# Routed and shared FFN: double-buffered row gathers with a staging copy, and the high half of the hidden activations moved from the Vector to the Scalar engine

A Trainium2 kernel in raw Bass, reviewed for correctness before it was run.

## The reference

~~~python
import numpy as np
import jax
import jax.numpy as jnp
def _softmax(x, axis=-1):
    return jax.nn.softmax(x, axis=axis)
def _gelu(x):
    return jax.nn.gelu(x, approximate=True)
def _silu(x):
    return jax.nn.silu(x)
def _sigmoid(x):
    return jax.nn.sigmoid(x)
def _layernorm(x, axis=-1, eps=1e-05):
    m = jnp.mean(x, axis=axis, keepdims=True)
    v = jnp.var(x, axis=axis, keepdims=True)
    return (x - m) / jnp.sqrt(v + eps)
def _scatter_add(tgt, idx, src, axis=0):
    return tgt.at[idx].add(src)
def _segment_sum(src, seg, n):
    return jax.ops.segment_sum(src, seg, n)
kernel_name = 'mk_gnn_ffn_d1_gnn_r8_fff848'
def setup_inputs(seed: int=0):
    np.random.seed(seed)
    _w = jnp.asarray
    def _rec_inputs():
        import jax
        import jax.numpy as jnp
        _gk = jax.random.key(seed)
        x = -0.0002117 + 1 * jax.random.normal(jax.random.fold_in(_gk, 1), (6250, 512), jnp.float32)
        _s = jax.random.randint(jax.random.fold_in(_gk, 2), (50000,), 0, 6250, jnp.int32)
        _d = jax.random.randint(jax.random.fold_in(_gk, 3), (50000,), 0, 6250, jnp.int32)
        _loop = jnp.arange(6250, dtype=jnp.int32)
        src = jnp.concatenate([_s, _d, _loop])
        dst = jnp.concatenate([_d, _s, _loop])
        _o = jnp.argsort(dst, stable=True)
        src = src[_o]
        dst = dst[_o]
        return (x, src, dst)
    x, src, dst = _rec_inputs()
    def _L0_gnn_setup():
        import jax, jax.numpy as jnp
        import numpy as np
        N = 6250
        E = 100000
        D = 512
        def _gcn_conv(x, edge_index, W, b):
            n = x.shape[0]
            xw = x @ W.T
            loop = jnp.arange(n, dtype=edge_index.dtype)
            row = jnp.concatenate([edge_index[0], loop])
            col = jnp.concatenate([edge_index[1], loop])
            deg = jax.ops.segment_sum(jnp.ones_like(row, dtype=xw.dtype), col, num_segments=n)
            dinv = jnp.where(deg > 0, jax.lax.rsqrt(deg), 0.0)
            norm = dinv[row] * dinv[col]
            msgs = norm[:, None] * xw[row]
            out = jax.ops.segment_sum(msgs, col, num_segments=n)
            return out + b
        def _batch_norm(h, gamma, beta, eps=1e-05):
            mean = jnp.mean(h, axis=0)
            var = jnp.var(h, axis=0)
            return (h - mean) * jax.lax.rsqrt(var + eps) * gamma + beta
        key = jax.random.key(seed)
        k1, k2, k3, k4, k5, k6 = jax.random.split(key, 6)
        x = jax.random.normal(k1, (N, D), dtype=jnp.float32)
        edge_index = jax.random.randint(k2, (2, E), 0, N, dtype=jnp.int64)
        W = jax.random.normal(k3, (D, D), dtype=jnp.float32) * (1.0 / np.sqrt(D))
        b = jnp.zeros((D,), dtype=jnp.float32)
        gamma = jnp.ones((D,), dtype=jnp.float32)
        beta = jnp.zeros((D,), dtype=jnp.float32)
        return {'x': x, 'edge_index': edge_index, 'W': W, 'b': b, 'gamma': gamma, 'beta': beta}
    _L0_gnn_all = _L0_gnn_setup()
    _L0_gnn_in = {k: v for k, v in _L0_gnn_all.items() if k in ('W', 'b', 'gamma', 'beta')}
    del _L0_gnn_all
    def _L0_ffn_setup():
        import jax, jax.numpy as jnp
        import numpy as np
        H = 512
        F = 256
        E = 16
        SHARED = 2
        TOP_K = 4
        B, S = (2, 256)
        def _mlp(x, w1, b1, w2, b2):
            return jax.nn.gelu(x @ w1 + b1, approximate=False) @ w2 + b2
        key = jax.random.key(seed)
        ks = jax.random.split(key, 10)
        sc = 0.02
        return {'hidden_states': jax.random.normal(ks[0], (B, S, H), dtype=jnp.float32), 'gate_w': jax.random.normal(ks[1], (E, H), dtype=jnp.float32) * sc, 're_w1': jax.random.normal(ks[2], (E, H, F), dtype=jnp.float32) * sc, 're_b1': jnp.zeros((E, F), dtype=jnp.float32), 're_w2': jax.random.normal(ks[3], (E, F, H), dtype=jnp.float32) * sc, 're_b2': jnp.zeros((E, H), dtype=jnp.float32), 'se_w1': jax.random.normal(ks[4], (SHARED, H, F), dtype=jnp.float32) * sc, 'se_b1': jnp.zeros((SHARED, F), dtype=jnp.float32), 'se_w2': jax.random.normal(ks[5], (SHARED, F, H), dtype=jnp.float32) * sc, 'se_b2': jnp.zeros((SHARED, H), dtype=jnp.float32)}
    _L0_ffn_all = _L0_ffn_setup()
    _L0_ffn_in = {k: v for k, v in _L0_ffn_all.items() if k in ('gate_w', 're_w1', 're_b1', 're_w2', 're_b2', 'se_w1', 'se_b1', 'se_w2', 'se_b2')}
    del _L0_ffn_all
    return {'x': x, 'src': src, 'dst': dst, 'L0_gnn_W': _L0_gnn_in['W'], 'L0_gnn_b': _L0_gnn_in['b'], 'L0_gnn_gamma': _L0_gnn_in['gamma'], 'L0_gnn_beta': _L0_gnn_in['beta'], 'L0_ffn_gate_w': _L0_ffn_in['gate_w'], 'L0_ffn_re_w1': _L0_ffn_in['re_w1'], 'L0_ffn_re_b1': _L0_ffn_in['re_b1'], 'L0_ffn_re_w2': _L0_ffn_in['re_w2'], 'L0_ffn_re_b2': _L0_ffn_in['re_b2'], 'L0_ffn_se_w1': _L0_ffn_in['se_w1'], 'L0_ffn_se_b1': _L0_ffn_in['se_b1'], 'L0_ffn_se_w2': _L0_ffn_in['se_w2'], 'L0_ffn_se_b2': _L0_ffn_in['se_b2']}
def reference(x, src, dst, L0_gnn_W, L0_gnn_b, L0_gnn_gamma, L0_gnn_beta, L0_ffn_gate_w, L0_ffn_re_w1, L0_ffn_re_b1, L0_ffn_re_w2, L0_ffn_re_b2, L0_ffn_se_w1, L0_ffn_se_b1, L0_ffn_se_w2, L0_ffn_se_b2):
    import jax
    import jax.numpy as jnp
    def _L0_gnn_ref(x, edge_index, W, b, gamma, beta):
        import jax, jax.numpy as jnp
        import numpy as np
        N = 6250
        E = 100000
        D = 512
        def _gcn_conv(x, edge_index, W, b):
            n = x.shape[0]
            xw = x @ W.T
            loop = jnp.arange(n, dtype=edge_index.dtype)
            row = jnp.concatenate([edge_index[0], loop])
            col = jnp.concatenate([edge_index[1], loop])
            deg = jax.ops.segment_sum(jnp.ones_like(row, dtype=xw.dtype), col, num_segments=n)
            dinv = jnp.where(deg > 0, jax.lax.rsqrt(deg), 0.0)
            norm = dinv[row] * dinv[col]
            msgs = norm[:, None] * xw[row]
            out = jax.ops.segment_sum(msgs, col, num_segments=n)
            return out + b
        def _batch_norm(h, gamma, beta, eps=1e-05):
            mean = jnp.mean(h, axis=0)
            var = jnp.var(h, axis=0)
            return (h - mean) * jax.lax.rsqrt(var + eps) * gamma + beta
        identity = x
        h = _gcn_conv(x, edge_index, W, b)
        h = _batch_norm(h, gamma, beta)
        h = jax.nn.gelu(h, approximate=False)
        return h + identity
    def _L0_ffn_ref(hidden_states, gate_w, re_w1, re_b1, re_w2, re_b2, se_w1, se_b1, se_w2, se_b2):
        import jax, jax.numpy as jnp
        import numpy as np
        H = 512
        F = 256
        E = 16
        SHARED = 2
        TOP_K = 4
        B, S = (2, 256)
        def _mlp(x, w1, b1, w2, b2):
            return jax.nn.gelu(x @ w1 + b1, approximate=False) @ w2 + b2
        b, s, h = hidden_states.shape
        x = hidden_states.reshape(-1, h)
        gate_probs = jax.nn.softmax(x @ gate_w.T, axis=-1)
        top_v, top_i = jax.lax.top_k(gate_probs, TOP_K)
        top_v = jax.nn.softmax(top_v, axis=-1)
        combine = jnp.einsum('tk,tke->te', top_v, jax.nn.one_hot(top_i, E, dtype=x.dtype))
        routed = jnp.zeros_like(x)
        for e in range(E):
            routed = routed + combine[:, e:e + 1] * _mlp(x, re_w1[e], re_b1[e], re_w2[e], re_b2[e])
        shared = jnp.zeros_like(x)
        for j in range(SHARED):
            shared = shared + _mlp(x, se_w1[j], se_b1[j], se_w2[j], se_b2[j])
        shared = shared / SHARED
        return (routed + shared).reshape(b, s, h)
    edge_index = jnp.stack([src, dst])
    x = x + _L0_gnn_ref(_layernorm(x, axis=-1), edge_index, L0_gnn_W, L0_gnn_b, L0_gnn_gamma, L0_gnn_beta)
    x = x + _L0_ffn_ref(_layernorm(x, axis=-1)[None], L0_ffn_gate_w, L0_ffn_re_w1, L0_ffn_re_b1, L0_ffn_re_w2, L0_ffn_re_b2, L0_ffn_se_w1, L0_ffn_se_b1, L0_ffn_se_w2, L0_ffn_se_b2)[0]
    return x
_drawn_inputs = setup_inputs
def setup_inputs(seed=0):
    import zlib
    import numpy as np
    out = dict(_drawn_inputs(seed))
    spreads = {'L0_gnn_b': (0.0, 0.8),
     'L0_gnn_gamma': (1.0, 0.2),
     'L0_gnn_beta': (0.0, 0.1),
     'L0_ffn_re_b1': (0.0, 0.8),
     'L0_ffn_re_b2': (0.0, 0.336),
     'L0_ffn_se_b1': (0.0, 0.8),
     'L0_ffn_se_b2': (0.0, 0.1)}
    factors = {'L0_ffn_re_w1': 3.01, 'L0_ffn_re_w2': 2.817}
    for name, (base, spread) in spreads.items():
        noise = np.random.default_rng([zlib.crc32(name.encode()), seed]).standard_normal(out[name].shape)
        drawn = base * np.exp(spread * noise) if base else spread * noise
        out[name] = jnp.asarray(drawn.astype(out[name].dtype))
    for name, factor in factors.items():
        out[name] = (out[name] * factor).astype(out[name].dtype)
    return out
~~~

## The kernel before

This version passed the check below.

Parts that the change does not touch are left out, as marked.

~~~python
from contextlib import ExitStack
import concourse.bass as bass
from concourse import mybir
F32 = mybir.dt.float32
F16 = mybir.dt.float16
I32 = mybir.dt.int32
ALU = mybir.AluOpType
ACT = mybir.ActivationFunctionType
AX = mybir.AxisListType
P = 128
N = 6250
D = 512
KD = D // P
T = -(-N // P)
NP = T * P
LAST = N - (T - 1) * P
EDGES = 106250
CHUNKS = -(-EDGES // P)
RING = 16
PACK = 2
LAG_PACKS = 3
LAG = (LAG_PACKS + 1) * PACK
CPART, CBLK = 128, 7
CPAD = CPART * CBLK
OH = 28
NB = CPAD // OH
GRP = 7
BIG = 1000
YS = 1024.0
TG = 16
GROUPS = -(-T // TG)
EPS = 1e-5
HID = 256
KH = HID // P
EXPERTS = 16
SHARED = 2
NE = EXPERTS + SHARED
TOP = 4
SB = 2 * P
ROUTED_SB = (NP * TOP + EXPERTS * SB) // SB
SHARED_SB = -(-NP // SB)
RB = 2 * ROUTED_SB
UNITS = SHARED * KH
WL = KD * HID
MAX_FROM, SPLIT_FROM = 2, 29
# ... lines 46 to 48 left out
def gnn_ffn(nc, x, src_cols, dst_cols, dst_rows, w_t, b_cols, gamma_cols, beta_cols, gate_t, w1, b1_cols, w2, b2, out):
    ytab = nc.dram_tensor("ytab", [NP, 2 * D], F16, kind="Internal").ap()
    x1tab = nc.dram_tensor("x1tab", [NP, D], F32, kind="Internal").ap()
    xntab = nc.dram_tensor("xntab", [NP, 2 * D], F16, kind="Internal").ap()
    wtab = nc.dram_tensor("wtab", [NE, P, 4 * WL], F16, kind="Internal").ap()
    btab = nc.dram_tensor("btab", [ROUTED_SB * SB, D], F32, kind="Internal").ap()
    with ExitStack() as ctx:
        def sb(name, shape, dt):
            return ctx.enter_context(nc.sbuf_tensor(name, shape, dt))
        def ps(name, shape, dt):
            return ctx.enter_context(nc.psum_tensor(name, shape, dt))
        def sem(name):
            return ctx.enter_context(nc.semaphore(name))
# ... lines 62 to 106 left out
        dinv_ys = sb("dinv_ys", [P, T], F32)
        wraw = sb("wraw", [P, 2, 2, WL], F32)
        st6 = wraw[:, 0, 0, 0:T * 6].rearrange("p (t s) -> p t s", s=6)
        mv = sb("mv", [P, T, 2], F32)
# ... lines 111 to 115 left out
        idx = sb("idx", [P, RING], I32)
        sel = sb("sel", [P, RING, P], F16)
        rows_flat = arena[:, 0:RING * 2 * D]
        sel_flat = sel[:, :, :].rearrange("p k n -> p (k n)")
        yself = sb("yself", [P, 2 * D], F16)
        agg_s = sb("agg_s", [P, D], F32)
        agg_ts = sb("agg_ts", [P, KD, P], F32)
# ... lines 123 to 132 left out
        scl = wex_s[:, :].bitcast(F32)
        scale_w1, scale_w2, scale_h, unscale_1, unscale_2 = (scl[:, i:i + 1] for i in range(5))
        b1c = sb("b1c", [P, NE * KH], F32)
        bn_a = sb("bn_a", [P, KD], F32)
# ... lines 137 to 146 left out
        idx4 = sb("idx4", [P, 2, TOP], I32)
        idx2 = sb("idx2", [P, 2, 2], I32)
        start_f = sb("start_f", [1, EXPERTS + 2], F32)
        start_i = sb("start_i", [1, EXPERTS + 2], I32)
        eb_i = sb("eb_i", [1, ROUTED_SB], I32)
        big16 = big[:, :].bitcast(F16)
        def views(base, specs):
            at, out_views = 0, []
            for shape, dt in specs:
                size = 1
                for q in shape:
                    size *= q
                width = size if dt == F16 else 2 * size
                v = base[:, at:at + width]
                if dt != F16:
                    v = v.bitcast(dt)
                if len(shape) > 1:
# ... lines 164 to 166 left out
                at += width
            return out_views
        logits, wk, slot_i, tok_i = views(wraw[:, :, :, :].rearrange("p a b n -> p (a b n)").bitcast(F16), [
            ((T, EXPERTS), F32), ((T, TOP), F32), ((T, TOP), I32), ((2 * ROUTED_SB + 2,), I32)])
        xr, x1, xn, x_ts, g_tile = views(arena, [((2, D), F32)] * 3 + [((2, KD, P), F32)] * 2)
        xn_row, b2s = views(arena[:, 12288:], [((2, 2 * D), F16), ((SHARED, D), F32)])
        x1b = sel_flat.bitcast(F32).rearrange("p (a d) -> p a d", a=2)
        G = (T, EXPERTS)
        (probs, hot, tmp_a, tmp_b, cum_a, cum_b, rank_s, mask16, rev16, top_v, vec_a, vec_b, r_f, b_f, tval,
         oh_r, oh_b, iota_b, vcol, ebt, iota_sb) = views(big16, [
            (G, F32), ((TOP,) + G, F32), (G, F32), (G, F32), (G, F32), (G, F32), (G, F32), (G, F16), (G, F32), ((TOP, T), F32),
            ((TOP, T), F32), ((TOP, T), F32), ((T, TOP), F32), ((T, TOP), F32), ((T,), F32),
            ((2, P), F16), ((2, RB), F16), ((RB,), F16), ((TG,), F32), ((ROUTED_SB, EXPERTS), F32), ((ROUTED_SB,), F32)])
        (tot_e, pre_e, pre_e2, blk_e) = views(arena[:, 10240:], [((EXPERTS,), F32), ((EXPERTS,), F32), ((EXPERTS,), F32), ((EXPERTS,), I32)])
        tok_f = views(arena[:, 11264:], [((2 * ROUTED_SB + 2,), F32)])[0]
        wsb, b2r, xg, x_hl, g_s, hh, hl, y_s, xs = views(big16, [
            ((2, 4 * WL), F16), ((EXPERTS, D), F32), ((2, 2 * D), F16), ((2, 2, KD, P), F16),
            ((KH, SB), F32), ((KH, SB), F16), ((KH, SB), F16), ((2, 2, D), F32), ((2, 2, 2 * D), F16)])
        yk, x1r, acc, gs_s, hhs, hls = views(arena, [
            ((2, TOP, D), F32), ((2, D), F32), ((2, D), F32), ((UNITS, SB), F32), ((UNITS, SB), F16), ((UNITS, SB), F16)])
        half_unscale = wex_f[:, 5:6]
        bank = [ps(f"bank{i}", [P, 512], F32) for i in range(8)]
        deg_ps, rt_ps = bank[0], bank[1]
        agg_b = [bank[2], bank[3]]
        def cut(b, k, w=P):
            return bank[b][:, 0:k * w].rearrange("p (k n) -> p k n", k=k)
        turned = [[bank[q + 6 * u][:, :].bitcast(F16)[:, 0:D].rearrange("p (k n) -> p k n", k=KD) for u in range(2)] for q in range(2)]
        at_ps, ht_ps, wm_ps = cut(4, KD), cut(5, KD), cut(6, 3)
        s_wraw0 = sem("s_wraw0")
        s_wraw1 = sem("s_wraw1")
        s_wused = sem("s_wused")
        s_wlo = sem("s_wlo")
# ... lines 199 to 227 left out
        s_bc = sem("s_bc")
        s_sub = sem("s_sub")
        s_exp = sem("s_exp")
        s_topv = sem("s_topv")
        s_exp2 = sem("s_exp2")
        s_mask = sem("s_mask")
        s_rank = sem("s_rank")
        s_route = sem("s_route")
        s_ohr = sem("s_ohr")
        s_inv = sem("s_inv")
        s_tok = sem("s_tok")
        s_b2 = sem("s_b2")
        s_wl0 = sem("s_wl0")
        s_wl1 = sem("s_wl1")
        s_ig = sem("s_ig")
        s_xg = [sem(f"s_xg{q}") for q in range(2)]
        s_spare = sem("s_spare")
        s_b2s = sem("s_b2s")
        s_x1b = sem("s_x1b")
        s_xnh = sem("s_xnh")
        s_xnl = sem("s_xnl")
        s_xs = [sem(f"s_xs{w}") for w in range(2)]
        s_st = sem("s_st")
        s_sxh = sem("s_sxh")
        s_sxl = sem("s_sxl")
        s_sl1 = sem("s_sl1")
        s_sg = sem("s_sg")
        s_shh = sem("s_shh")
        s_shl = sem("s_shl")
        s_sl2 = sem("s_sl2")
        s_base = sem("s_base")
        s_t = sem("s_t")
        s_xhi = sem("s_xhi")
        s_xlo = sem("s_xlo")
        s_l1 = sem("s_l1")
        s_g = sem("s_g")
        s_hlo = sem("s_hlo")
        s_l2 = sem("s_l2")
        s_y = sem("s_y")
        s_bst0 = sem("s_bst0")
# ... lines 268 to 282 left out
        s_mv2 = sem("s_mv2")
        s_hhi = sem("s_hhi")
        s_fd = sem("s_fd")
        s_hst = sem("s_hst")
# ... lines 287 to 327 left out
        def _(sp):
# ... lines 329 to 371 left out
            def store_rows(t, j):
                sp.wait_ge(s_x1b, t + 1)
                sp.dma_start(xt(x1tab, t), x1b[:, j, :]).then_inc(s_x1st[j], 16)
                sp.wait_ge(s_xnl, t + 1)
                sp.dma_start(xt(xntab, t), xn_row[:, j, :]).then_inc(s_xnst[j], 16)
            for t in range(2):
                sp.dma_start(xr[:, t, :], xt(x, t)).then_inc(s_xr[t], 16)
# ... lines 379 to 396 left out
            sp.wait_ge(s_tok, 1)
            sp.dma_start(b2r[:, :, :], b2[0:EXPERTS].unsqueeze(0).to_broadcast([P, EXPERTS, D])).then_inc(s_b2, 16)
            for j in range(2):
                sp.dma_start(wsb[:, j, :], wtab[j]).then_inc(s_wl[j], 16)
            def load_xs(s, w, nq):
                sp.dma_start(xs[:, w, 0:nq, :], xntab[bass.ds(s * SB, nq * P), :].rearrange("(q p) d -> p q d", q=nq)).then_inc(s_xs[w], 16)
            def load_x1(t, q):
                sp.dma_start(x1r[:, q, :], xt(x1tab, t)).then_inc(s_fl[q], 16)
# ... lines 405 to 407 left out
            with sp.Fori(1, NE // 2) as i:
                for j in range(2):
                    done = sp.value_load(start_i[0:1, bass.ds(2 * i + j - 1, 1)], min_val=1, max_val=ROUTED_SB)
                    sp.wait_ge(s_l2, done)
                    sp.dma_start(wsb[:, j, :], wtab[bass.ds(2 * i + j, 1)].rearrange("e p n -> p (e n)")).then_inc(s_wl[j], 16)
            def store_out(t, q):
                sp.wait_ge(s_acc, t + 1)
# ... lines 415 to 433 left out
        def _(pool):
# ... lines 435 to 470 left out
            def gathers(g, first):
                for q in range(RING // PACK):
                    pool.wait_ge(s_sel, CPAD + g * RING + (q + 1) * PACK)
                    pool.sem_inc(s_go, 1)
                    for k in range(q * PACK, (q + 1) * PACK):
                        pool.indirect_dma_start(rows[:, k, :], None, ytab, bass.IndirectOffsetOnAxis(ap=idx[:, k:k + 1], axis=0)).then_inc(s_gather[q], 16)
                    if q >= LAG_PACKS or not first:
                        pool.wait_ge(s_gather[(q - LAG_PACKS) % (RING // PACK)], (g + 1 if q >= LAG_PACKS else g) * 16 * PACK)
# ... lines 479 to 487 left out
            def rstd2(t, j, steady):
                pool.wait_ge(s_ve2, t + 1)
                pool.sem_inc(s_go, 1)
                pool.tensor_tensor(r2[:, j:j + 1], ve2[:, j:j + 1], mhalf[:, 0:1], ALU.pow).then_inc(s_r2, 1)
                if steady:
                    pool.wait_ge(s_x1st[j], 8 * (t - j))
                    pool.sem_inc(s_go, 1)
                pool.tensor_tensor(x1b[:, j, :], x1[:, j, :], b2s[:, 0, :], ALU.add).then_inc(s_x1b, 1)
            pool.wait_ge(s_b2s, 16)
# ... lines 497 to 500 left out
            with pool.Fori(1, T // 2) as h:
                for j in range(2):
                    pool.wait_ge(s_nb2, 2 * h + j - 1)
                    pool.sem_inc(s_go, 1)
                    pool.wait_ge(s_xn, 2 * h + j - 1)
                    pool.sem_inc(s_go, 1)
                    rstd2(2 * h + j, j, True)
            pool.wait_ge(s_xn, T - 2)
            rstd2(T - 1, 0, True)
            pool.wait_ge(s_lgc, T)
            pool.iota(rev16, [[0, T], [-1, EXPERTS]], base=EXPERTS, channel_multiplier=0, allow_small_or_imprecise_dtypes=True).then_inc(s_bc, 1)
            pool.iota(iota_b, [[1, RB]], base=0, channel_multiplier=0, allow_small_or_imprecise_dtypes=True).then_inc(s_bc, 1)
            pool.iota(vcol, [[P, TG]], base=1, channel_multiplier=1, allow_small_or_imprecise_dtypes=True).then_inc(s_bc, 1)
            pool.iota(iota_sb, [[1, ROUTED_SB]], base=0, channel_multiplier=0, allow_small_or_imprecise_dtypes=True).then_inc(s_bc, 1)
            pool.iota(tok_f, [[P, RB + 2]], base=0, channel_multiplier=1, allow_small_or_imprecise_dtypes=True).then_inc(s_bc, 1)
            pool.wait_ge(s_tok, 1)
            pool.wait_ge(s_atab, 1)
            def gather(b, j, wait):
                pool.tensor_copy(idx2[:, j, :], tok_i[:, bass.ds(2 * b, 2)]).then_inc(s_ig, 1)
                pool.wait_ge(s_ig, b + 1)
                pool.sem_inc(s_go, 1)
                for q in range(2):
                    if wait:
                        pool.wait_ge(s_t, 2 * b + q)
                        pool.sem_inc(s_go, 1)
                    pool.indirect_dma_start(xg[:, q, :], None, xntab, bass.IndirectOffsetOnAxis(ap=idx2[:, j, q:q + 1], axis=0)).then_inc(s_xg[q], 16)
            def store_y(after, j):
                b = after - 2
                pool.wait_ge(s_y, 2 * after)
                pool.sem_inc(s_go, 1)
                pool.dma_start(btab[bass.ds(b * SB, SB), :].rearrange("(q p) d -> p q d", q=2), y_s[:, j, :, :]).then_inc(s_bst[j], 16)
            pairs = pool.value_load(start_i[0:1, EXPERTS + 1:EXPERTS + 2], min_val=EXPERTS // 2, max_val=ROUTED_SB // 2)
            gather(0, 0, False)
            gather(1, 1, True)
            with pool.Fori(1, pairs) as h:
                for j in range(2):
                    gather(2 * h + j, j, True)
                    store_y(2 * h + j, j)
            gather(pairs * 2, 0, True)
            store_y(pairs * 2, 0)
            store_y(pairs * 2 + 1, 1)
            for j in range(2):
                pool.wait_ge(s_bst[j], pairs * 16)
            pool.sem_inc(s_go, 1)
            def gather4(t, j, wait):
                if wait:
                    pool.wait_ge(s_acc, t - 1)
                    pool.sem_inc(s_go, 1)
                pool.tensor_copy(idx4[:, j, :], slot_i[:, bass.ds(t, 1), :].rearrange("p a k -> p (a k)")).then_inc(s_i4, 1)
                pool.wait_ge(s_i4, t + 1)
                pool.sem_inc(s_go, 1)
                for k in range(TOP):
                    pool.indirect_dma_start(yk[:, j, k, :], None, btab, bass.IndirectOffsetOnAxis(ap=idx4[:, j, k:k + 1], axis=0)).then_inc(s_yk[j], 16)
            for t in range(2):
                gather4(t, t, False)
# ... lines 556 to 560 left out
        def _(dve):
# ... lines 562 to 665 left out
            def weight_max(e, j):
                dve.wait_ge(s_wraw[j], 16 * (e - j) + 32)
                nc.vector.tensor_reduce(wmx[:, 0, bass.ds(e, 1)], wraw[:, j, 0, :], AX.X, ALU.max, apply_absolute_value=True)
                nc.vector.tensor_reduce(wmx[:, 1, bass.ds(e, 1)], wraw[:, j, 1, :], AX.X, ALU.max, apply_absolute_value=True).then_inc(s_wused, 1)
            def weight_split(e, j, wait):
                dve.wait_ge(s_wraw[j], 16 * (e - j) + 32 + 16 * NE)
                if wait:
                    dve.wait_ge(s_wst[j], 8 * (e - j))
                for w in range(2):
# ... lines 675 to 680 left out
            MAX_TO = MAX_FROM + NE
# ... lines 682 to 781 left out
            V = nc.vector
# ... lines 783 to 804 left out
            HG = T * EXPERTS // 2
# ... lines 806 to 851 left out
            link(V.tensor_tensor(wk, vec_a.rearrange("p k t -> p t k"), vec_b[:, 0, :].unsqueeze(2).to_broadcast([P, T, TOP]), ALU.mult))
            def places(t, g, wait):
                for k in range(TOP):
                    j = k % 2
                    if wait or k >= 2:
                        dve.wait_ge(s_inv, t * TOP + k - 1)
                    nc.vector.tensor_scalar(oh_r[:, j, :], iota16[:, :], r_f[:, bass.ds(t, 1), k:k + 1].rearrange("p a k -> p (a k)"), None, ALU.is_equal)
                    nc.vector.tensor_scalar(oh_b[:, j, :], iota_b, b_f[:, bass.ds(t, 1), k:k + 1].rearrange("p a k -> p (a k)"),
                                            vcol[:, bass.ds(t - g * TG, 1)], ALU.is_equal, ALU.mult).then_inc(s_ohr, 1)
            places(0, 0, False)
            for g in range(GROUPS):
                with dve.Fori(max(1, g * TG), min(T, (g + 1) * TG)) as t:
                    places(t, g, True)
            dve.wait_ge(s_inv, T * TOP + 1)
            grp_ps = [bank[4 + g // 2][:, g % 2 * RB:(g % 2 + 1) * RB] for g in range(GROUPS)]
            tok_v, tok_g = tok_f[:, 0:RB], tmp_a.rearrange("p t e -> p (t e)")[:, 0:RB]
            link(V.tensor_scalar(tok_v, grp_ps[0], 1.0, None, ALU.subtract))
            for g in range(1, GROUPS):
                link(V.tensor_tensor(tok_v, grp_ps[g], tok_v, ALU.add))
                link(V.tensor_scalar(tok_g, grp_ps[g], 0.0, float(g * TG * P), ALU.is_gt, ALU.mult))
                link(V.tensor_tensor(tok_v, tok_v, tok_g, ALU.add))
            link(V.tensor_scalar(tok_f, tok_f, 0.0, float(NP - 1), ALU.max, ALU.min))
            link(V.tensor_copy(tok_i, tok_f))
            dve.sem_inc(s_tok, 1)
            def low_x(b):
                for q in range(2):
                    dve.wait_ge(s_t, 2 * b + q + 2)
                    if q == 0:
                        dve.wait_ge(s_l1, KH * b + 1)
                    nc.vector.tensor_copy(x_hl[:, q, 1], turned[q][1]).then_inc(s_xlo, 1)
            def hidden(b, wait):
                for m in range(KH):
                    dve.wait_ge(s_g, 2 * b + m + 3)
                    if m == 0 and wait:
                        dve.wait_ge(s_l2, b)
                    nc.vector.tensor_scalar(hh[:, m, :], g_s[:, m, :], scale_h, None, ALU.mult).then_inc(s_hhi, 1)
                    dve.wait_ge(s_hhi, 2 * b + m + 1)
                    nc.vector.scalar_tensor_tensor(hl[:, m, :], g_s[:, m, :], scale_h, hh[:, m, :], ALU.mult, ALU.subtract).then_inc(s_hlo, 1)
            def results(b, j, wait):
                e = dve.value_load(eb_i[0:1, bass.ds(b, 1)], min_val=0, max_val=EXPERTS - 1)
                dve.wait_ge(s_l2, b + 1)
                if wait:
                    dve.wait_ge(s_bst[j], 8 * (b - j))
                for q in range(2):
                    nc.vector.scalar_tensor_tensor(y_s[:, j, q, :].unsqueeze(1), bank[4 + q][:, :].unsqueeze(1), unscale_2, b2r[:, bass.ds(e, 1), :], ALU.mult, ALU.add).then_inc(s_y, 1)
            dve.wait_ge(s_b2, 16)
            dve.sem_inc(s_l1, 1)
            link(V.tensor_scalar(half_unscale, unscale_2, 1.0 / SHARED, None, ALU.mult))
            low_x(0)
            for b in range(2):
                hidden(b, b > 0)
                low_x(b + 1)
                results(b, b, False)
            pairs = dve.value_load(start_i[0:1, EXPERTS + 1:EXPERTS + 2], min_val=EXPERTS // 2, max_val=ROUTED_SB // 2)
            with dve.Fori(1, pairs) as h:
                for j in range(2):
                    hidden(2 * h + j, True)
                    low_x(2 * h + j + 1)
                    results(2 * h + j, j, True)
            def low_s(s, nq):
                for q in range(nq):
                    dve.wait_ge(s_st, 2 * s + q + 1)
                    nc.vector.tensor_copy(x_hl[:, q, 1], turned[q][1]).then_inc(s_sxl, 1)
            def hidden_s(s, units, nq):
                for u in units:
                    dve.wait_ge(s_sg, UNITS * s + u + 3)
                    nc.vector.tensor_scalar(hhs[:, u, 0:nq * P], gs_s[:, u, 0:nq * P], scale_h, None, ALU.mult).then_inc(s_shh, 1)
                    dve.wait_ge(s_shh, UNITS * s + u + 1)
                    nc.vector.scalar_tensor_tensor(hls[:, u, 0:nq * P], gs_s[:, u, 0:nq * P], scale_h, hhs[:, u, 0:nq * P], ALU.mult, ALU.subtract).then_inc(s_shl, 1)
            def base(s, nq, wait):
                dve.wait_ge(s_sl2, s + 1)
                for q in range(nq):
                    dve.wait_ge(s_fl[q], 16 * s + 16)
                    if wait:
                        dve.wait_ge(s_ost[q], 16 * s)
                    V.scalar_tensor_tensor(acc[:, q, :], bank[4 + q][:, :], half_unscale, x1r[:, q, :], ALU.mult, ALU.add).then_inc(s_base, 1)
            def choices(s, q):
                t = 2 * s + q
                dve.wait_ge(s_yk[q], 64 * s + 64)
                dve.wait_ge(s_base, t + 3)
                for k in range(TOP):
                    if k:
                        dve.wait_ge(s_fd, (TOP - 1) * t + k)
                    V.scalar_tensor_tensor(acc[:, q, :], yk[:, q, k, :], wk[:, bass.ds(t, 1), k:k + 1].rearrange("p a k -> p (a k)"), acc[:, q, :],
                                           ALU.mult, ALU.add).then_inc(s_fd if k < TOP - 1 else s_acc, 1)
            def step_s(s, nq, next_nq, wait):
                base(s - 1, 2, wait)
                choices(s - 1, 0)
                hidden_s(s, range(0, KH), nq)
                choices(s - 1, 1)
                hidden_s(s, range(KH, UNITS), nq)
                low_s(s + 1, next_nq)
            low_s(0, 2)
            hidden_s(0, range(UNITS), 2)
            low_s(1, 2)
            step_s(1, 2, 2, False)
            with dve.Fori(2, SHARED_SB - 2) as s:
                step_s(s, 2, 2, True)
            step_s(SHARED_SB - 2, 2, 1, True)
            step_s(SHARED_SB - 1, 1, 0, True)
            base(SHARED_SB - 1, 1, True)
            choices(SHARED_SB - 1, 0)
        @block.scalar
        def _(act):
            act.wait_ge(s_ysc, 1)
            def rows_hi(g, k):
                t = g * GRP + k
                nc.scalar.activation(z[:, k, :], x_all[:, bass.ds(t, 1), :].rearrange("p a d -> p (a d)"), ACT.Identity, bias=ybi[:, bass.ds(t, 1)],
                                     scale=ysc[:, bass.ds(t, 1)]).then_inc(s_z, 1)
                act.wait_ge(s_z, t + 1)
                nc.scalar.activation(yrow[:, k, 0:D], z[:, k, :], ACT.Copy).then_inc(s_yhi, 1)
            for k in range(GRP):
                rows_hi(0, k)
# ... lines 965 to 973 left out
            def finish_tile(t, par, more=True):
                act.wait_ge(s_agg, t + 2)
                act.dma_start(yself[:, :], yv[:, bass.ds(t + 1, 1), :]).then_inc(s_yself, 16) if more else None
                act.wait_ge(s_at, t + 1)
                nc.scalar.activation(agg_s[:, :], agg_b[par][:, :], ACT.Copy, scale=dinv_ys[:, bass.ds(t, 1)]).then_inc(s_aggs, 1)
                act.wait_ge(s_at, t + 2)
                nc.scalar.activation(agg_ts[:, :, :], at_ps[:, :, :], ACT.Copy).then_inc(s_ats, 1)
                act.wait_ge(s_ht, t + 1)
                for m in range(KD):
# ... lines 983 to 991 left out
            def gelu_tile(t, j, steady):
                if steady:
                    act.wait_ge(s_t1, t - 1)
                for m in range(KD):
                    last = nc.scalar.activation(g_tile[:, j, m, :], h_t[:, m, bass.ds(t * P, P)], ACT.Gelu, bias=bn_b[:, m:m + 1], scale=bn_a[:, m:m + 1])
                last.then_inc(s_gelu, 1)
            def norm_row(t, j, steady):
                act.wait_ge(s_nb2, t + 1)
                if steady:
                    act.wait_ge(s_t2, t - 1)
                    act.wait_ge(s_xnl, t - 1)
                nc.scalar.activation(xn[:, j, :], x1[:, j, :], ACT.Identity, bias=nb2[:, j:j + 1], scale=r2[:, j:j + 1]).then_inc(s_xn, 1)
                if steady:
                    act.wait_ge(s_xnst[j], 8 * (t - j))
                act.wait_ge(s_xn, t + 1)
                nc.scalar.activation(xn_row[:, j, 0:D], xn[:, j, :], ACT.Copy, scale=YS).then_inc(s_xnh, 1)
            def keep_turned(t, j, steady):
                act.wait_ge(s_t2, t + 1)
                if steady:
                    act.wait_ge(s_lg, t - 1)
                nc.scalar.activation(x_ts[:, j], cut(2 + j, KD), ACT.Copy).then_inc(s_xT, 1)
            gelu_tile(0, 0, False)
            gelu_tile(1, 1, False)
# ... lines 1015 to 1034 left out
            act.wait_ge(s_topv, 1)
            nc.scalar.activation(vec_a, vec_a, ACT.Exp).then_inc(s_exp2, 1)
            def high_x(b):
                for q in range(2):
                    act.wait_ge(s_t, 2 * b + q + 2)
                    if q == 0:
                        act.wait_ge(s_l1, KH * b + 1)
                    nc.scalar.activation(x_hl[:, q, 0], turned[q][0], ACT.Copy).then_inc(s_xhi, 1)
            def gelu(b, wait):
                e = act.value_load(eb_i[0:1, bass.ds(b, 1)], min_val=0, max_val=EXPERTS - 1)
                for m in range(KH):
                    act.wait_ge(s_l1, 2 * b + m + 2)
                    if wait:
                        act.wait_ge(s_hlo, 2 * b + m - 1)
                    nc.scalar.activation(g_s[:, m, :], bank[2 + m][:, 0:SB], ACT.Gelu, bias=b1c[:, bass.ds(e * KH + m, 1)], scale=unscale_1).then_inc(s_g, 1)
            act.sem_inc(s_g, 2)
            act.wait_ge(s_tok, 1)
            high_x(0)
            gelu(0, False)
            high_x(1)
            blocks = act.value_load(start_i[0:1, EXPERTS:EXPERTS + 1], min_val=EXPERTS, max_val=ROUTED_SB)
            with act.Fori(1, blocks) as b:
                gelu(b, True)
                high_x(b + 1)
            def high_s(s, nq):
                for q in range(nq):
                    act.wait_ge(s_st, 2 * s + q + 1)
                    nc.scalar.activation(x_hl[:, q, 0], turned[q][0], ACT.Copy).then_inc(s_sxh, 1)
            def gelu_s(s, nq):
                for u in range(UNITS):
                    act.wait_ge(s_sl1, UNITS * s + u + 1)
                    nc.scalar.activation(gs_s[:, u, 0:nq * P], bank[2 + u % 2][:, 0:nq * P], ACT.Gelu,
                                         bias=b1c[:, EXPERTS * KH + u:EXPERTS * KH + u + 1], scale=unscale_1).then_inc(s_sg, 1)
            act.sem_inc(s_sg, 2)
            high_s(0, 2)
            with act.Fori(0, SHARED_SB - 2) as s:
                gelu_s(s, 2)
                high_s(s + 1, 2)
            gelu_s(SHARED_SB - 2, 2)
            high_s(SHARED_SB - 1, 1)
            gelu_s(SHARED_SB - 1, 1)
        @block.tensor
        def _(pe):
            pe.wait_ge(s_const, 13)
            nc.tensor.matmul(deg_ps[:, 0:T], ones[0:1, 0:P], ones[0:1, 0:T], start=True, stop=False)
            with pe.Fori(0, NB // 2) as i:
                for k in range(2):
                    pe.wait_ge(s_oh, 4 * i + 2 * k + 2)
                    for c in range(OH):
                        mm = nc.tensor.matmul(deg_ps[:, 0:T], oh_l[:, k, :, c], oh_h[:, k, :, c], start=False, stop=False)
                    mm.then_inc(s_ohused, 1)
# ... lines 1086 to 1100 left out
            def gather_sum(t, par):
# ... lines 1102 to 1117 left out
                nc.tensor.matmul(agg_b[par][:, :], ident16[:, :], yself[:, D:2 * D], start=False, stop=True).then_inc(s_agg, 1)
            def turn(t):
                pe.wait_ge(s_aggs, t + 3)
                for k in range(KD):
# ... lines 1122 to 1132 left out
            def pair(h):
                for j in range(2):
                    gather_sum(2 * h + j + 1, (j + 1) % 2)
                    turn(2 * h + j)
                    project(2 * h + j)
            with pe.Fori(0, (MAX_FROM + NE) // 2) as h:
# ... lines 1139 to 1143 left out
            with pe.Fori((MAX_FROM + NE) // 2, T // 2) as h:
                pair(h)
            turn(T - 1)
            project(T - 1)
            pe.wait_ge(s_gate, 16)
# ... lines 1149 to 1191 left out
            HG = T * EXPERTS // 2
# ... lines 1193 to 1198 left out
            for g in range(GROUPS):
                o = bank[4 + g // 2][:, g % 2 * RB:(g % 2 + 1) * RB]
                with pe.Fori(g * TG, min(T, (g + 1) * TG)) as t:
                    for k in range(TOP):
                        pe.wait_ge(s_ohr, t * TOP + k + 1)
                        nc.tensor.matmul(o, oh_r[:, k % 2, :], oh_b[:, k % 2, :], start=False, stop=False).then_inc(s_inv, 1)
            for c in range(2):
                mm = nc.tensor.matmul(bank[4 + c][:, 0:2 * RB], zero16[:, 0:P], zero16[:, 0:2 * RB], start=False, stop=True)
            mm.then_inc(s_inv, 1)
            def turn(dst, src):
                for u in range(2):
                    for m in range(KD):
                        mm = nc.tensor.transpose(dst[u][:, m, :], src[:, u * D + m * P:u * D + (m + 1) * P], ident16[:, :])
                return mm
            def turn_rows(b, q):
                pe.wait_ge(s_xg[q], 16 * b + 16)
                turn(turned[q], xg[:, q, :]).then_inc(s_t, 1)
            def halves(w):
                return (wsb[:, w, 0:2 * WL].rearrange("p (s k n) -> p s k n", s=2, k=KD),
                        wsb[:, w, 2 * WL:4 * WL].rearrange("p (s k n) -> p s k n", s=2, k=KH))
            def first_layer(o, w1_parts, m, nq):
                for k in range(KD):
                    for u, v in ((0, 0), (0, 1), (1, 0)):
                        mm = nc.tensor.matmul(o, w1_parts[:, u, k, m * P:(m + 1) * P], x_hl[:, 0:nq, v, k, :], start=(k == 0 and u == 0 and v == 0),
                                              stop=(k == KD - 1 and u == 1))
                return mm
            def superblock(b, w):
                W1, W2 = halves(w)
                pe.wait_ge(s_xhi, 2 * b + 2)
                pe.wait_ge(s_xlo, 2 * b + 2)
                for m in range(KH):
                    pe.wait_ge(s_g, 2 * b + m + 1)
                    first_layer(bank[2 + m][:, 0:SB].rearrange("p (q n) -> p q n", q=2), W1, m, 2).then_inc(s_l1, 1)
                turn_rows(b + 1, 0)
                pe.wait_ge(s_y, 2 * b + 2)
                for m in range(KH):
                    pe.wait_ge(s_hlo, 2 * b + m + 1)
                    for q in range(2):
                        for u, v in ((0, hh), (0, hl), (1, hh)):
                            mm = nc.tensor.matmul(bank[4 + q][:, :], v[:, m, q * P:(q + 1) * P], W2[:, u, m, :], start=(m == 0 and u == 0 and v is hh),
                                                  stop=(m == KH - 1 and u == 1))
                    if m == 0:
                        turn_rows(b + 1, 1)
                mm.then_inc(s_l2, 1)
            pe.wait_ge(s_tok, 1)
            pe.sem_inc(s_y, 2)
            pe.sem_inc(s_t, 1)
            for q in range(2):
                turn_rows(0, q)
            with pe.Fori(0, EXPERTS // 2) as i:
                for w in range(2):
                    pe.wait_ge(s_wl[w], 16 * i + 16)
                    pe.sem_inc(s_go, 1)
                    b_from = pe.value_load(start_i[0:1, bass.ds(2 * i + w, 1)], min_val=0, max_val=ROUTED_SB)
                    b_to = pe.value_load(start_i[0:1, bass.ds(2 * i + w + 1, 1)], min_val=1, max_val=ROUTED_SB)
                    with pe.Fori(b_from, b_to) as b:
                        superblock(b, w)
            def turn_s(s, w, q):
                pe.wait_ge(s_xs[w], 8 * (s - w) + 16)
                turn(turned[q], xs[:, w, q, :]).then_inc(s_st, 1)
            def shared_block(s, w, nq, next_nq):
                pe.wait_ge(s_sxh, 2 * s + nq)
                pe.wait_ge(s_sxl, 2 * s + nq)
                for u in range(UNITS):
                    pe.wait_ge(s_sg, UNITS * s + u + 1)
                    o = bank[2 + u % 2][:, 0:nq * P].rearrange("p (q n) -> p q n", q=nq)
                    first_layer(o, halves(u // KH)[0], u % KH, nq).then_inc(s_sl1, 1)
                if next_nq:
                    turn_s(s + 1, 1 - w, 0)
                pe.wait_ge(s_base, 2 * s + 2)
                for u in range(UNITS):
                    W2 = halves(u // KH)[1]
                    pe.wait_ge(s_shl, UNITS * s + u + 1)
                    for q in range(nq):
                        for part, v in ((0, hhs), (0, hls), (1, hhs)):
                            mm = nc.tensor.matmul(bank[4 + q][:, :], v[:, u, q * P:(q + 1) * P], W2[:, part, u % KH, :], start=(u == 0 and part == 0 and v is hhs),
                                                  stop=(u == UNITS - 1 and part == 1))
                    if u == 1 and next_nq == 2:
                        turn_s(s + 1, 1 - w, 1)
                mm.then_inc(s_sl2, 1)
            pe.sem_inc(s_go, 1)
            blocks = pe.value_load(start_i[0:1, EXPERTS:EXPERTS + 1], min_val=EXPERTS, max_val=ROUTED_SB)
            pe.wait_ge(s_xhi, blocks * 2 + 2)
            pe.wait_ge(s_xlo, blocks * 2 + 2)
            pe.wait_ge(s_g, blocks * KH + 2)
            pe.wait_ge(s_y, blocks * 2 + 2)
            for w in range(2):
                pe.wait_ge(s_wl[w], 16 * (NE // 2))
            pe.sem_inc(s_base, 2)
            for q in range(2):
                turn_s(0, 0, q)
            with pe.Fori(0, SHARED_SB // 2 - 1) as h:
                for w in range(2):
                    shared_block(2 * h + w, w, 2, 2)
            shared_block(SHARED_SB - 3, 0, 2, 2)
            shared_block(SHARED_SB - 2, 1, 2, 1)
            shared_block(SHARED_SB - 1, 0, 1, 0)
def kernel(x, src, dst, L0_gnn_W, L0_gnn_b, L0_gnn_gamma, L0_gnn_beta, L0_ffn_gate_w, L0_ffn_re_w1, L0_ffn_re_b1, L0_ffn_re_w2, L0_ffn_re_b2, L0_ffn_se_w1, L0_ffn_se_b1, L0_ffn_se_w2, L0_ffn_se_b2):
# ... lines 1297 to 1317 left out
    for name, a in laid.items():
        a = np.ascontiguousarray(a)
        arrays[f"in_{name}"] = a
        args.append(nc.dram_tensor(f"in_{name}", a.shape, mybir.dt.from_np(a.dtype), kind="ExternalInput").ap())
    args.append(nc.dram_tensor("out_x", (NP, D), F32, kind="ExternalOutput").ap())
# ... lines 1323 to 1326 left out
~~~

## The change

The change lets the indirect gathers of routed rows run further ahead. `xg` gets two slots per row half, each with its own DMA semaphore, and the Vector engine copies an arrived block into `x_in`, from which TensorE transposes. To pay for the extra Vector work, the fp16 high part of the hidden activations (`hh`, `hhs`) is now produced on the Scalar engine right after the Gelu, as a scaled Copy. The Vector engine keeps only the low part and is released by `s_hhi` and `s_shh`.

~~~diff
--- before.py
+++ after.py
@@ -178,10 +178,10 @@
             ((TOP, T), F32), ((TOP, T), F32), ((T, TOP), F32), ((T, TOP), F32), ((T,), F32),
             ((2, P), F16), ((2, RB), F16), ((RB,), F16), ((TG,), F32), ((ROUTED_SB, EXPERTS), F32), ((ROUTED_SB,), F32)])
         (tot_e, pre_e, pre_e2, blk_e) = views(arena[:, 10240:], [((EXPERTS,), F32), ((EXPERTS,), F32), ((EXPERTS,), F32), ((EXPERTS,), I32)])
         tok_f = views(arena[:, 11264:], [((2 * ROUTED_SB + 2,), F32)])[0]
-        wsb, b2r, xg, x_hl, g_s, hh, hl, y_s, xs = views(big16, [
-            ((2, 4 * WL), F16), ((EXPERTS, D), F32), ((2, 2 * D), F16), ((2, 2, KD, P), F16),
+        wsb, b2r, xg, x_in, x_hl, g_s, hh, hl, y_s, xs = views(big16, [
+            ((2, 4 * WL), F16), ((EXPERTS, D), F32), ((2, 2, 2 * D), F16), ((2, 2 * D), F16), ((2, 2, KD, P), F16),
             ((KH, SB), F32), ((KH, SB), F16), ((KH, SB), F16), ((2, 2, D), F32), ((2, 2, 2 * D), F16)])
         yk, x1r, acc, gs_s, hhs, hls = views(arena, [
             ((2, TOP, D), F32), ((2, D), F32), ((2, D), F32), ((UNITS, SB), F32), ((UNITS, SB), F16), ((UNITS, SB), F16)])
         half_unscale = wex_f[:, 5:6]
@@ -239,9 +239,10 @@
         s_b2 = sem("s_b2")
         s_wl0 = sem("s_wl0")
         s_wl1 = sem("s_wl1")
         s_ig = sem("s_ig")
-        s_xg = [sem(f"s_xg{q}") for q in range(2)]
+        s_xg = [[sem(f"s_xg{j}{q}") for q in range(2)] for j in range(2)]
+        s_xin = sem("s_xin")
         s_spare = sem("s_spare")
         s_b2s = sem("s_b2s")
         s_x1b = sem("s_x1b")
         s_xnh = sem("s_xnh")
@@ -515,24 +516,24 @@
             pool.iota(tok_f, [[P, RB + 2]], base=0, channel_multiplier=1, allow_small_or_imprecise_dtypes=True).then_inc(s_bc, 1)
             pool.wait_ge(s_tok, 1)
             pool.wait_ge(s_atab, 1)
             def gather(b, j, wait):
+                if wait:
+                    pool.wait_ge(s_xin, 2 * b + 2)
+                    pool.sem_inc(s_go, 1)
                 pool.tensor_copy(idx2[:, j, :], tok_i[:, bass.ds(2 * b, 2)]).then_inc(s_ig, 1)
                 pool.wait_ge(s_ig, b + 1)
                 pool.sem_inc(s_go, 1)
                 for q in range(2):
-                    if wait:
-                        pool.wait_ge(s_t, 2 * b + q)
-                        pool.sem_inc(s_go, 1)
-                    pool.indirect_dma_start(xg[:, q, :], None, xntab, bass.IndirectOffsetOnAxis(ap=idx2[:, j, q:q + 1], axis=0)).then_inc(s_xg[q], 16)
+                    pool.indirect_dma_start(xg[:, j, q, :], None, xntab, bass.IndirectOffsetOnAxis(ap=idx2[:, j, q:q + 1], axis=0)).then_inc(s_xg[j][q], 16)
             def store_y(after, j):
                 b = after - 2
                 pool.wait_ge(s_y, 2 * after)
                 pool.sem_inc(s_go, 1)
                 pool.dma_start(btab[bass.ds(b * SB, SB), :].rearrange("(q p) d -> p q d", q=2), y_s[:, j, :, :]).then_inc(s_bst[j], 16)
             pairs = pool.value_load(start_i[0:1, EXPERTS + 1:EXPERTS + 2], min_val=EXPERTS // 2, max_val=ROUTED_SB // 2)
             gather(0, 0, False)
-            gather(1, 1, True)
+            gather(1, 1, False)
             with pool.Fori(1, pairs) as h:
                 for j in range(2):
                     gather(2 * h + j, j, True)
                     store_y(2 * h + j, j)
@@ -872,20 +873,22 @@
                 link(V.tensor_tensor(tok_v, tok_v, tok_g, ALU.add))
             link(V.tensor_scalar(tok_f, tok_f, 0.0, float(NP - 1), ALU.max, ALU.min))
             link(V.tensor_copy(tok_i, tok_f))
             dve.sem_inc(s_tok, 1)
+            def take_rows(b, j, wait):
+                for q in range(2):
+                    dve.wait_ge(s_xg[j][q], 8 * (b - j) + 16)
+                    if wait:
+                        dve.wait_ge(s_t, 2 * b + q)
+                    nc.vector.tensor_copy(x_in[:, q, :], xg[:, j, q, :]).then_inc(s_xin, 1)
             def low_x(b):
                 for q in range(2):
                     dve.wait_ge(s_t, 2 * b + q + 2)
                     if q == 0:
                         dve.wait_ge(s_l1, KH * b + 1)
                     nc.vector.tensor_copy(x_hl[:, q, 1], turned[q][1]).then_inc(s_xlo, 1)
-            def hidden(b, wait):
+            def hidden(b):
                 for m in range(KH):
-                    dve.wait_ge(s_g, 2 * b + m + 3)
-                    if m == 0 and wait:
-                        dve.wait_ge(s_l2, b)
-                    nc.vector.tensor_scalar(hh[:, m, :], g_s[:, m, :], scale_h, None, ALU.mult).then_inc(s_hhi, 1)
                     dve.wait_ge(s_hhi, 2 * b + m + 1)
                     nc.vector.scalar_tensor_tensor(hl[:, m, :], g_s[:, m, :], scale_h, hh[:, m, :], ALU.mult, ALU.subtract).then_inc(s_hlo, 1)
             def results(b, j, wait):
                 e = dve.value_load(eb_i[0:1, bass.ds(b, 1)], min_val=0, max_val=EXPERTS - 1)
@@ -896,27 +899,29 @@
                     nc.vector.scalar_tensor_tensor(y_s[:, j, q, :].unsqueeze(1), bank[4 + q][:, :].unsqueeze(1), unscale_2, b2r[:, bass.ds(e, 1), :], ALU.mult, ALU.add).then_inc(s_y, 1)
             dve.wait_ge(s_b2, 16)
             dve.sem_inc(s_l1, 1)
             link(V.tensor_scalar(half_unscale, unscale_2, 1.0 / SHARED, None, ALU.mult))
+            dve.sem_inc(s_xin, 4)
+            take_rows(0, 0, False)
             low_x(0)
             for b in range(2):
-                hidden(b, b > 0)
+                take_rows(b + 1, 1 - b, True)
+                hidden(b)
                 low_x(b + 1)
                 results(b, b, False)
             pairs = dve.value_load(start_i[0:1, EXPERTS + 1:EXPERTS + 2], min_val=EXPERTS // 2, max_val=ROUTED_SB // 2)
             with dve.Fori(1, pairs) as h:
                 for j in range(2):
-                    hidden(2 * h + j, True)
+                    take_rows(2 * h + j + 1, 1 - j, True)
+                    hidden(2 * h + j)
                     low_x(2 * h + j + 1)
                     results(2 * h + j, j, True)
             def low_s(s, nq):
                 for q in range(nq):
                     dve.wait_ge(s_st, 2 * s + q + 1)
                     nc.vector.tensor_copy(x_hl[:, q, 1], turned[q][1]).then_inc(s_sxl, 1)
             def hidden_s(s, units, nq):
                 for u in units:
-                    dve.wait_ge(s_sg, UNITS * s + u + 3)
-                    nc.vector.tensor_scalar(hhs[:, u, 0:nq * P], gs_s[:, u, 0:nq * P], scale_h, None, ALU.mult).then_inc(s_shh, 1)
                     dve.wait_ge(s_shh, UNITS * s + u + 1)
                     nc.vector.scalar_tensor_tensor(hls[:, u, 0:nq * P], gs_s[:, u, 0:nq * P], scale_h, hhs[:, u, 0:nq * P], ALU.mult, ALU.subtract).then_inc(s_shl, 1)
             def base(s, nq, wait):
                 dve.wait_ge(s_sl2, s + 1)
@@ -1046,8 +1051,12 @@
                     act.wait_ge(s_l1, 2 * b + m + 2)
                     if wait:
                         act.wait_ge(s_hlo, 2 * b + m - 1)
                     nc.scalar.activation(g_s[:, m, :], bank[2 + m][:, 0:SB], ACT.Gelu, bias=b1c[:, bass.ds(e * KH + m, 1)], scale=unscale_1).then_inc(s_g, 1)
+                    act.wait_ge(s_g, 2 * b + m + 3)
+                    if m == 0 and wait:
+                        act.wait_ge(s_l2, b)
+                    nc.scalar.activation(hh[:, m, :], g_s[:, m, :], ACT.Copy, scale=scale_h).then_inc(s_hhi, 1)
             act.sem_inc(s_g, 2)
             act.wait_ge(s_tok, 1)
             high_x(0)
             gelu(0, False)
@@ -1059,16 +1068,22 @@
             def high_s(s, nq):
                 for q in range(nq):
                     act.wait_ge(s_st, 2 * s + q + 1)
                     nc.scalar.activation(x_hl[:, q, 0], turned[q][0], ACT.Copy).then_inc(s_sxh, 1)
-            def gelu_s(s, nq):
+            def gelu_s(s, nq, wait=True):
                 for u in range(UNITS):
                     act.wait_ge(s_sl1, UNITS * s + u + 1)
                     nc.scalar.activation(gs_s[:, u, 0:nq * P], bank[2 + u % 2][:, 0:nq * P], ACT.Gelu,
                                          bias=b1c[:, EXPERTS * KH + u:EXPERTS * KH + u + 1], scale=unscale_1).then_inc(s_sg, 1)
+                    act.wait_ge(s_sg, UNITS * s + u + 3)
+                    if u == 0 and wait:
+                        act.wait_ge(s_sl2, s)
+                    nc.scalar.activation(hhs[:, u, 0:nq * P], gs_s[:, u, 0:nq * P], ACT.Copy, scale=scale_h).then_inc(s_shh, 1)
             act.sem_inc(s_sg, 2)
             high_s(0, 2)
-            with act.Fori(0, SHARED_SB - 2) as s:
+            gelu_s(0, 2, False)
+            high_s(1, 2)
+            with act.Fori(1, SHARED_SB - 2) as s:
                 gelu_s(s, 2)
                 high_s(s + 1, 2)
             gelu_s(SHARED_SB - 2, 2)
             high_s(SHARED_SB - 1, 1)
@@ -1210,10 +1225,10 @@
                     for m in range(KD):
                         mm = nc.tensor.transpose(dst[u][:, m, :], src[:, u * D + m * P:u * D + (m + 1) * P], ident16[:, :])
                 return mm
             def turn_rows(b, q):
-                pe.wait_ge(s_xg[q], 16 * b + 16)
-                turn(turned[q], xg[:, q, :]).then_inc(s_t, 1)
+                pe.wait_ge(s_xin, 2 * b + q + 5)
+                turn(turned[q], x_in[:, q, :]).then_inc(s_t, 1)
             def halves(w):
                 return (wsb[:, w, 0:2 * WL].rearrange("p (s k n) -> p s k n", s=2, k=KD),
                         wsb[:, w, 2 * WL:4 * WL].rearrange("p (s k n) -> p s k n", s=2, k=KH))
             def first_layer(o, w1_parts, m, nq):
~~~

## The check

The check is the build for the chip, then a run in the instruction-level simulator with its race detector on. The run must end, and the outputs must be finite and agree with the reference within bounds. The ways it can end:

A. it passes
B. a data race: two accesses to the same memory (SBUF, PSUM or DRAM) that nothing orders, a PSUM bank conflict among them
C. a semaphore race: a wait that different increments can meet, or an increment or clear that is not ordered with a wait and can change what the wait sees
D. deadlock or hang: instructions wait on each other for ever, whether the build finds the cycle, the simulator stops, or the run times out
E. NaN or inf turns up in an output or on the way
F. wrong values: finite, but they differ from the reference by more than the check allows
G. a read of memory that was never written or still holds another tile's data, or an access out of bounds
H. the build refuses the kernel: no space, an operand or instruction that the hardware rules do not allow, or a check of the builder such as low-precision accumulation
I. the chip stops the program with an error

## The review, before the run

**s_xin counts.** The Vector engine adds 4 once, then 1 per `take_rows` copy, so after copy (b,q) the value is 2b+q+5.
- PE waits `2 * b + q + 5` in `turn_rows`, which is exact.
- Pool waits `2 * b + 2` in `gather(b)`, which equals 4+2(b-2)+2, so both halves of block b-2 have left `xg[:, j]`.
- Only the Vector engine increments it, in order.

**xg slots.** Pool issues gathers 0, 1, then 2..2·pairs-1, then 2·pairs. The Vector engine takes 0, 1, 2, then 2h+1 and 2h+2 up to 2·pairs, so the sets match. `8 * (b - j) + 16` gives 16, 16, 32, 32 for b=0..3 on slots 0,1,0,1. Each `s_xg[j][q]` has one DMA in flight, because the next gather into a slot waits for the copy that consumed the last.

**idx2.** The overwrite comes after the `s_xin` wait. That implies both DMAs of block b-2 have landed, so their offsets have been read. `gather(1, 1, False)` uses a fresh slot.

**x_in.** `s_t` is 2b+q+2 after `turn_rows(b,q)`. `take_rows(b)` waits `2 * b + q`, which is `turn_rows(b-1,q)` finished. Block 0 needs no wait.

**Routed order and deadlock.**
- Vector runs `take_rows(b+1)`, `hidden(b)`, `low_x(b+1)`, `results(b)`.
- `take_rows(b+1)` needs the transposes of b, done in superblock b-1 before `s_l2`, and gather b+1.
- Pool reaches gather b+1 after `store_y(b)`, which needs only results of b-2.
- PE's `turn_rows(b+1, …)` needs `take_rows(b+1)`, which precedes every Vector wait on superblock b's hidden values. No cycle remains.

**g_s, hh, hl.**
- ACT waits `s_g` at `2 * b + m + 3`, which counts its own Gelu over the starting 2, then writes `hh`.
- Reuse of `hh` is held by `act.wait_ge(s_l2, b)` at m=0; m=1 follows in program order.
- Vector waits `s_hhi`, which carries the `g_s` write, the `hh` write and the `s_l2` wait, so dropping its own `s_g` and `s_l2` waits loses nothing.
- PE waits `s_hlo`, and `hl` was computed after `hh`, so both operands are ready.
- The next Gelu into `g_s` waits `2 * b + m - 1`, that is `hl` of b-1; that also covers ACT's own read.
- ACT reaches the `s_l2` wait only after the first layer of block b, when PE has already issued block b-1's second layer.

**Shared phase.**
- `SHARED_SB` is 25. ACT runs `gelu_s` for 0, 1..22, 23, 24 and `high_s` for 0, 1, 2..23, 24, as before.
- `hhs` reuse waits `s_sl2 >= s`, which is blocks 0..s-1 finished.
- `gs_s` reuse is still ordered through `s_sl1`, because PE passed every `s_shl` wait of s-1 first.
- `hls` follows `base(s-1)`, which waits `s_sl2 >= s`; `hidden_s(0)` has no predecessor.
- `hhs` covers the old `b2s[:, 0]`. Pool's last reads precede its `s_bc` iotas, Vector's routing and `s_tok`, on which ACT waits.

**Space.** The FFN views of `big16` grow from 38912 to 43008 fp16 elements. The allocation is not shown. A buffer that holds `x_all` or `h_t` in fp32 has T·D = 25088 words, or 50176 fp16 elements, so the views fit. Everything from `xg` on lies over older data that `s_tok` retires. Routing views end near 24938, so only `xg` q=0 of slot 0 overlaps them, as the old buffer did.

**Operands and numerics.** ACT Copy with a `[P, 1]` scale into SBUF is already used with `dinv_ys`. Scale and cast to fp16 round as the Vector form did, and `hl` subtracts the stored `hh`. The fp16 staging copy is exact. ACT already reads `unscale_1` from the same scale storage, and `scale_h` is ordered by `s_tok`.

**PSUM.** The moved work touches SBUF only; bank waits are unchanged.

**Least trust.** The unshown size of `big` and any other tenant of its tail; after that, the ACT write of `hh` over PE's previous read, which the `s_l2` wait closes.

A 86%, B 4%, C 2%, D 3%, E 0.5%, F 1.5%, G 1%, H 1.5%, I 0.5%

Forecast: A

## The result

The version passed the check.

## Which parts matter

Each of these was run through the same check:

- the change without its part at lines 519 to 526 (from `pool.tensor_copy(idx2[:, j, :], tok_i[:, bass.ds(2 * b, 2)]).then_inc(`) of the kernel before: was refused by the build ("AssertionError: indirect_dma_start: the out AP [[50176, 128], [1024, 2], [1, 1024]] is on the non-indexed side and has 3 dims, but the non-indexed side may have at most two, [partitions, one contiguous run]. For a deeper pattern TRN2 leaves rows unwritten or writes the wrong cells. Merge the free dims (for example `t[:].rearrange("p a b -> p (a b)")`), drop a size-1 dim, or issue one indirect DMA per run. /   line 1338, in kernel: gnn_ffn(nc, *args) /   line 434, in gnn_ffn: @block.gpsimd")

## Why

The pass shows that the build, the race detector and the comparison accept the version. It does not say which line carries which order, so the reasons below come from the code except where a run is named.

**Arrival of a gathered block.** Gathers of blocks b and b+1 may now be in flight together. Each slot and half has its own semaphore, and the Vector engine waits `dve.wait_ge(s_xg[j][q], 8 * (b - j) + 16)`. That is 16 for blocks 0 and 1 and 32 for blocks 2 and 3, so each use of a slot adds exactly one 16. Had both slots kept one semaphore per half, increments of one gather could have filled the wait for the other. The Trainium skill's "DMA: Bandwidth & Descriptors" warns of this and asks for one semaphore per in-flight slot. That variant was not run.

**Reuse of a slot.** The copy of block b, half q leaves `s_xin` at 4 + 2b + q + 1. Pool's `pool.wait_ge(s_xin, 2 * b + 2)` is the value after both copies of block b-2, the last reader of the slot. PE's `pe.wait_ge(s_xin, 2 * b + q + 5)` is the value after its own copy. One less on either side would let a gather overwrite rows being copied, or a transpose read the old block. Neither slip was run.

**Reuse of `x_in`.** `turn_rows(b, q)` leaves `s_t` at 2b+q+2, because PE starts it at 1. The wait `dve.wait_ge(s_t, 2 * b + q)` is therefore the transpose of block b-1, half q, which is the last read of that half.

**Deadlock.** In PE order, `turn_rows(b + 1, 0)` stands after block b's first layer. In Vector order, `take_rows` of block b+1 stands before `hidden(b)` and before `low_x` of block b+1. PE waits on that copy, and `low_x` later waits on PE's transposes. If `low_x` stood first, it would wait for a transpose that waits for a copy behind it. The copy's own waits are on the transposes of block b and on Pool's gather. For b of 2 or more Pool reaches that gather after `store_y(b)`, which needs results of block b-2, earlier in Vector order; the gather's own `s_xin` wait is for copies of block b-1, also earlier.

**`hh` and `hl`.** Before writing `hh`, ACT waits for its own Gelu (`act.wait_ge(s_g, 2 * b + m + 3)`), and at m = 0, from block 1 on, it also does `act.wait_ge(s_l2, b)`. The second wait keeps it off `hh` while block b-1's second layer reads it. It cannot hang: ACT has already passed the `s_l1` wait for block b, and PE issues that layer after block b-1's second layer. The Vector engine writes `hl` after `s_hhi`, and `results` of block b-1, earlier in its stream, already waited for the same `s_l2`. In the shared phase `act.wait_ge(s_sl2, s)` does the same for `hhs`.

**Numbers.** The staging copy is fp16 to fp16. `hl` subtracts the `hh` that was stored, so the low part corrects whatever rounding ACT used.

**The run with a part left out.** With the old gather body, `xg[:, q, :]` on the four-dimensional `xg` selects both halves of slot q, and the build refuses an out AP of three dims. So slot index `j` in the destination is needed. The run stopped before simulation and says nothing about any semaphore. Its AP does show a row of 50176 elements. The new views total 43008, so they fit.

Not settled: which of the new waits are strictly needed, and the left-out lines that compute `start_i`.

## On a chip

The pass leaves speed open: the fp16 `take_rows` copies may run in a 2-port mode, and the Trainium skill's "SBUF — State Buffer" says that such a copy locks GpSimd out of the port it needs to write descriptors, so the gathers issued from Pool may be delayed. Whether the deeper gathering gains time on a chip was not run. For correctness, the new dependencies traced above are ordered by semaphore waits, some of them through a chain of engines, and nothing shown points to a difference there.

## The review in hindsight

The forecast was right. The deciding step was turning the `s_xin` offsets into numbers: 2b+q+5 after each copy, against Pool's 2b+2 and PE's 2b+q+5, together with the `s_l2` wait that moved to ACT along with the write of `hh`.

Of what it trusted least, the size of `big` was inferred as 50176 fp16 elements from the shape of a buffer it might hold. The refused build prints exactly that row length, so the inference held.

Its deadlock paragraph is thin at one point. It says the copy precedes the Vector waits on hidden values, which is right, but `hidden(b)` does not itself depend on that copy. The Vector waits that do are those of `low_x` of block b+1, for transposes that need the copy, and of `results(b)`, for a second layer that PE finishes issuing after those transposes. It also places the transposes of block b in superblock b-1, which is not so for block 0; PE issues those before its loop. Neither changes the result.

## What to carry to other kernels

When a gather buffer gains a slot, give each in-flight slot its own DMA semaphore, and work out the consumer's count for the first four blocks. When a write moves to another engine, move the wait that protected the previous reader with it, and check that the remaining writer is still ordered. When a tile gains a dimension, recheck every access with its old indices: here the build caught an indirect DMA destination because it had three dims where at most two are allowed; an old index that still gives an accepted shape would not be caught by that rule.
